# Folding the attention gate and both top-2 softmax weights into the probability matrix of a hand-synchronised gated cross-attention and FFN kernel

A Trainium2 kernel in raw Bass, reviewed for correctness before it was run.

## The reference

~~~python
import numpy as np
import jax
import jax.numpy as jnp
def _softmax(x, axis=-1):
    return jax.nn.softmax(x, axis=axis)
def _gelu(x):
    return jax.nn.gelu(x, approximate=True)
def _silu(x):
    return jax.nn.silu(x)
def _sigmoid(x):
    return jax.nn.sigmoid(x)
def _layernorm(x, axis=-1, eps=1e-05):
    m = jnp.mean(x, axis=axis, keepdims=True)
    v = jnp.var(x, axis=axis, keepdims=True)
    return (x - m) / jnp.sqrt(v + eps)
def _scatter_add(tgt, idx, src, axis=0):
    return tgt.at[idx].add(src)
def _segment_sum(src, seg, n):
    return jax.ops.segment_sum(src, seg, n)
kernel_name = 'mk_flamingo_gated_d1_seqx_r8_09de60'
def setup_inputs(seed: int=0):
    np.random.seed(seed)
    _w = jnp.asarray
    def _rec_inputs():
        import jax
        import jax.numpy as jnp
        _rk = jax.random.key(seed)
        x = -0.000125 + 0.9999 * jax.random.normal(jax.random.fold_in(_rk, 1), (8, 256, 256), jnp.float32)
        _lenS = 256 - jax.random.randint(jax.random.fold_in(_rk, 7), (8,), 0, max(1, 256 // 4) + 1, jnp.int32)
        _lenS2 = 64 - jax.random.randint(jax.random.fold_in(_rk, 8), (8,), 0, max(1, 64 // 4) + 1, jnp.int32)
        _ctx_2048P = jax.random.normal(jax.random.fold_in(_rk, 11), (8, 16, 256), jnp.float32)
        _ctx_2048c = jax.random.dirichlet(jax.random.fold_in(_rk, 511), 0.3 * jnp.ones((16,), jnp.float32), (8, 64))
        _ctx_2048t = jnp.einsum('bsk,bkd->bsd', _ctx_2048c, _ctx_2048P)
        _ctx_2048t = _ctx_2048t * jax.lax.rsqrt(jnp.mean(jnp.square(_ctx_2048t)) + 1e-12) * 0.953939
        ctx_2048 = 0.00222621 + 0.99962 * (_ctx_2048t + 0.3 * jax.random.normal(jax.random.fold_in(_rk, 611), (8, 64, 256), jnp.float32))
        itok_Sx4_0_63 = jax.random.randint(jax.random.fold_in(_rk, 12), (256, 4), 0, 64, jnp.int32)
        _g = jax.random.normal(jax.random.fold_in(_rk, 9001), (2, 1), jnp.float32)
        _g = jnp.sign(_g) * jnp.maximum(jnp.abs(_g), 1.0) + (_g == 0) * 1.0
        g_xattn = _g[0]
        g_ffn = _g[1]
        return (x, ctx_2048, itok_Sx4_0_63, g_xattn, g_ffn)
    x, ctx_2048, itok_Sx4_0_63, g_xattn, g_ffn = _rec_inputs()
    def _L0_xattn_setup():
        import math
        import jax, jax.numpy as jnp
        import numpy as np
        B, S, D, N, K, TOPK = (4, 512, 256, 64, 4, 2)
        key = jax.random.key(seed)
        k0, k1, k2, k3, k4 = jax.random.split(key, 5)
        token_states = jax.random.normal(k0, (B, S, D), dtype=jnp.float32)
        set_states = jax.random.normal(k1, (B, N, D), dtype=jnp.float32)
        desc_router = jax.random.normal(k2, (N, D), dtype=jnp.float32)
        token_to_sets = jax.random.randint(k3, (S, K), 0, N)
        bound = 1.0 / math.sqrt(D)
        W_q = jax.random.uniform(k4, (D, D), jnp.float32, -bound, bound)
        b_q = jnp.zeros((D,), jnp.float32)
        return {'token_states': token_states, 'set_states': set_states, 'desc_router': desc_router, 'W_q': W_q, 'b_q': b_q, 'token_to_sets': token_to_sets}
    _L0_xattn_all = _L0_xattn_setup()
    _L0_xattn_in = {k: v for k, v in _L0_xattn_all.items() if k in ('desc_router', 'W_q', 'b_q')}
    del _L0_xattn_all
    def _L0_ffn_setup():
        import jax, jax.numpy as jnp
        import numpy as np
        BLOCK_SIZE = 32
        HIDDEN_SIZE = 256
        MLP_DIM = 2048
        NVFP4_LUT = jnp.array([0.0, 0.5, 1.0, 1.5, 2.0, 3.0, 4.0, 6.0, 0.0, -0.5, -1.0, -1.5, -2.0, -3.0, -4.0, -6.0], dtype=jnp.float32)
        def dequant_nvfp4(W_packed, scales, block=BLOCK_SIZE):
            N = W_packed.shape[0]
            low = W_packed & 15
            high = W_packed >> 4 & 15
            idx = jnp.stack([low, high], axis=-1).reshape(N, -1)
            vals = NVFP4_LUT[idx]
            K = vals.shape[1]
            vals = vals.reshape(N, K // block, block) * scales[:, :, None]
            return vals.reshape(N, K)
        key = jax.random.key(seed)
        ks = jax.random.split(key, 7)
        x = jax.random.normal(ks[0], (4, 32, HIDDEN_SIZE), dtype=jnp.float32)
        gate_W_packed = jax.random.randint(ks[1], (MLP_DIM, HIDDEN_SIZE // 2), 0, 32, dtype=jnp.int32)
        gate_scales = jax.random.uniform(ks[2], (MLP_DIM, HIDDEN_SIZE // BLOCK_SIZE), dtype=jnp.float32) * 0.1 + 0.001
        up_W_packed = jax.random.randint(ks[3], (MLP_DIM, HIDDEN_SIZE // 2), 0, 32, dtype=jnp.int32)
        up_scales = jax.random.uniform(ks[4], (MLP_DIM, HIDDEN_SIZE // BLOCK_SIZE), dtype=jnp.float32) * 0.1 + 0.001
        down_W_packed = jax.random.randint(ks[5], (HIDDEN_SIZE, MLP_DIM // 2), 0, 32, dtype=jnp.int32)
        down_scales = jax.random.uniform(ks[6], (HIDDEN_SIZE, MLP_DIM // BLOCK_SIZE), dtype=jnp.float32) * 0.1 + 0.001
        return {'x': x, 'gate_W_packed': gate_W_packed, 'gate_scales': gate_scales, 'up_W_packed': up_W_packed, 'up_scales': up_scales, 'down_W_packed': down_W_packed, 'down_scales': down_scales}
    _L0_ffn_all = _L0_ffn_setup()
    _L0_ffn_in = {k: v for k, v in _L0_ffn_all.items() if k in ('gate_W_packed', 'gate_scales', 'up_W_packed', 'up_scales', 'down_W_packed', 'down_scales')}
    del _L0_ffn_all
    return {'x': x, 'ctx_2048': ctx_2048, 'itok_Sx4_0_63': itok_Sx4_0_63, 'g_xattn': g_xattn, 'g_ffn': g_ffn, 'L0_xattn_desc_router': _L0_xattn_in['desc_router'], 'L0_xattn_W_q': _L0_xattn_in['W_q'], 'L0_xattn_b_q': _L0_xattn_in['b_q'], 'L0_ffn_gate_W_packed': _L0_ffn_in['gate_W_packed'], 'L0_ffn_gate_scales': _L0_ffn_in['gate_scales'], 'L0_ffn_up_W_packed': _L0_ffn_in['up_W_packed'], 'L0_ffn_up_scales': _L0_ffn_in['up_scales'], 'L0_ffn_down_W_packed': _L0_ffn_in['down_W_packed'], 'L0_ffn_down_scales': _L0_ffn_in['down_scales']}
def reference(x, ctx_2048, itok_Sx4_0_63, g_xattn, g_ffn, L0_xattn_desc_router, L0_xattn_W_q, L0_xattn_b_q, L0_ffn_gate_W_packed, L0_ffn_gate_scales, L0_ffn_up_W_packed, L0_ffn_up_scales, L0_ffn_down_W_packed, L0_ffn_down_scales):
    import jax
    import jax.numpy as jnp
    def _L0_xattn_ref(token_states, set_states, desc_router, W_q, b_q, token_to_sets):
        import math
        import jax, jax.numpy as jnp
        import numpy as np
        B, S, D, N, K, TOPK = (4, 512, 256, 64, 4, 2)
        batch, seq_len, d = token_states.shape
        num_sets = set_states.shape[1]
        scale = 1.0 / math.sqrt(d)
        q = jnp.einsum('bsd,ed->bse', token_states, W_q) + b_q
        scores = jnp.einsum('bse,ne->bsn', q, desc_router) * scale
        valid = token_to_sets >= 0
        mask = ((token_to_sets[:, :, None] == jnp.arange(num_sets)[None, None, :]) & valid[:, :, None]).any(axis=1)
        neg_inf = jnp.array(-jnp.inf, scores.dtype)
        scores = jnp.where(mask[None, :, :], scores, neg_inf)
        topk_vals, topk_idx = jax.lax.top_k(scores, TOPK)
        b_i = jnp.arange(batch)[:, None, None]
        s_i = jnp.arange(seq_len)[None, :, None]
        scores = jnp.full_like(scores, neg_inf).at[b_i, s_i, topk_idx].set(topk_vals)
        weights = jax.nn.softmax(scores, axis=-1)
        return jnp.einsum('bsn,bnd->bsd', weights, set_states)
    def _L0_ffn_ref(x, gate_W_packed, gate_scales, up_W_packed, up_scales, down_W_packed, down_scales):
        import jax, jax.numpy as jnp
        import numpy as np
        BLOCK_SIZE = 32
        HIDDEN_SIZE = 256
        MLP_DIM = 2048
        NVFP4_LUT = jnp.array([0.0, 0.5, 1.0, 1.5, 2.0, 3.0, 4.0, 6.0, 0.0, -0.5, -1.0, -1.5, -2.0, -3.0, -4.0, -6.0], dtype=jnp.float32)
        def dequant_nvfp4(W_packed, scales, block=BLOCK_SIZE):
            N = W_packed.shape[0]
            low = W_packed & 15
            high = W_packed >> 4 & 15
            idx = jnp.stack([low, high], axis=-1).reshape(N, -1)
            vals = NVFP4_LUT[idx]
            K = vals.shape[1]
            vals = vals.reshape(N, K // block, block) * scales[:, :, None]
            return vals.reshape(N, K)
        B, S, H = x.shape
        xt = x.reshape(B * S, H)
        Wg = dequant_nvfp4(gate_W_packed, gate_scales)
        Wu = dequant_nvfp4(up_W_packed, up_scales)
        Wd = dequant_nvfp4(down_W_packed, down_scales)
        gate = jnp.einsum('th,nh->tn', xt, Wg)
        up = jnp.einsum('th,nh->tn', xt, Wu)
        gelu = jnp.tanh(0.7978845608028654 * (gate + 0.044715 * gate ** 3)) * gate * 0.5 + gate * 0.5
        inter = gelu * up
        out = jnp.einsum('tn,hn->th', inter, Wd)
        return out.reshape(B, S, H)
    x = x + jnp.tanh(g_xattn[0]) * _L0_xattn_ref(_layernorm(x, axis=-1), ctx_2048, L0_xattn_desc_router, L0_xattn_W_q, L0_xattn_b_q, itok_Sx4_0_63)
    x = x + jnp.tanh(g_ffn[0]) * _L0_ffn_ref(_layernorm(x, axis=-1), L0_ffn_gate_W_packed, L0_ffn_gate_scales, L0_ffn_up_W_packed, L0_ffn_up_scales, L0_ffn_down_W_packed, L0_ffn_down_scales)
    return x
_drawn_inputs = setup_inputs
def setup_inputs(seed=0):
    import zlib
    import numpy as np
    out = dict(_drawn_inputs(seed))
    spreads = {'L0_xattn_b_q': (0.0, 0.1)}
    factors = {}
    for name, (base, spread) in spreads.items():
        noise = np.random.default_rng([zlib.crc32(name.encode()), seed]).standard_normal(out[name].shape)
        drawn = base * np.exp(spread * noise) if base else spread * noise
        out[name] = jnp.asarray(drawn.astype(out[name].dtype))
    for name, factor in factors.items():
        out[name] = (out[name] * factor).astype(out[name].dtype)
    return out
~~~

## The kernel before

This version passed the check below.

Parts that the change does not touch are left out, as marked.

~~~python
from contextlib import ExitStack
import concourse.bass as bass
from concourse import mybir
ALU = mybir.AluOpType
ACT = mybir.ActivationFunctionType
AXIS = mybir.AxisListType
F32 = mybir.dt.float32
F32R = mybir.dt.float32r
BF16 = mybir.dt.bfloat16
I32 = mybir.dt.int32
U32 = mybir.dt.uint32
U8 = mybir.dt.uint8
F8E5 = mybir.dt.float8e5
P = 128
LN_EPS = 1e-5
MASKED = -3.0e38
GELU_CUBIC = 0.044715
GELU_SCALE = 0.7978845608028654
LOW_NIBBLES = 0x0F0F0F0F
CODE_BITS = 0x8E8E8E8E - (1 << 32)
FP4_SHIFT = 16384.0
def build_program(
# ... lines 23 to 38 left out
):
    BATCH, SEQ, D = x.shape
    SETS = ctx_sets.shape[1]
    PICKS = token_sets.shape[1]
    MLP = gate_packed.shape[0]
    KT = D // P
    HALVES = SEQ // P
    CB = 2
    CHUNKS = BATCH // CB
    ST = SEQ
    TOK = CB * ST
    UNITS = MLP // P
    STEPS = CHUNKS * UNITS
    PAIRS = UNITS // 2
    GROUPS = PAIRS // 2
    BLK = 32
    SEGS = 6
    CODES = SEGS * P
    NB = 2 * P // BLK
    GU = 4 * P
    RING = 2
    GU_RING = 3
    LAG = 2
    SCORE_SCALE = float(D) ** -0.5
# ... lines 63 to 66 left out
    AT_OUT = (12, 15)
# ... lines 68 to 74 left out
    with ExitStack() as stack:
        def sb(name, shape, dt=F32):
            return stack.enter_context(nc.sbuf_tensor(name, shape, dt))
        def psum(name, shape):
            return stack.enter_context(nc.psum_tensor(name, shape, F32))
        def sem(name):
            return stack.enter_context(nc.semaphore(name))
        x_sb = sb("x_sb", [P, BATCH, HALVES * D])
        ctx_sb = sb("ctx_sb", [SETS, BATCH, D])
        tok_sb = sb("tok_sb", [P, HALVES, PICKS], I32)
        router_sb = sb("router_sb", [SETS, D])
        wq_mean = sb("wq_mean", [P, KT])
        wq_mean_neg = sb("wq_mean_neg", [P, KT])
        bq_sb = sb("bq_sb", [P, KT])
        router_t = sb("router_t", [P, KT, SETS])
        score_w = sb("score_w", [P, KT, SETS])
        iota_i = sb("iota_i", [P, SETS], I32)
        iota_f = sb("iota_f", [P, SETS])
        allowed = sb("allowed", [P, HALVES, SETS])
        score_bias = sb("score_bias", [P, HALVES, SETS])
        gates_in = sb("gates_in", [P, 2])
        gates = sb("gates", [P, 2])
        half_gate = sb("half_gate", [P, 1])
        ident = sb("ident", [P, P])
        minus_half = sb("minus_half", [P, HALVES])
        stats_1 = sb("stats_1", [P, CB, HALVES, 6])
        moments_1 = sb("moments_1", [P, CB, HALVES, 2])
        var_1 = sb("var_1", [P, CB, HALVES])
        rstd_1 = sb("rstd_1", [P, CB, HALVES])
        stats_2 = sb("stats_2", [P, CB, HALVES, 6])
        moments_2 = sb("moments_2", [P, CB, HALVES, 2])
        var_2 = sb("var_2", [P, CB, HALVES])
        rstd_2 = sb("rstd_2", [P, CB, HALVES])
        x_t = sb("x_t", [P, CB, KT, ST])
        normed = sb("normed", [P, CB, HALVES, D])
        scores = sb("scores", [P, CB, HALVES, SETS])
        top8 = sb("top8", [P, CB, HALVES, 8])
        top8_at = sb("top8_at", [P, CB, HALVES, 8], U32)
        top2_at = sb("top2_at", [P, CB, HALVES, 2])
        lead = sb("lead", [P, CB, HALVES])
        lead_tanh = sb("lead_tanh", [P, CB, HALVES])
        ratio = sb("ratio", [P, CB, HALVES])
        first_weight = sb("first_weight", [P, CB, HALVES])
        second = sb("second", [P, CB, HALVES, SETS])
        probs = sb("probs", [P, CB, HALVES, SETS])
        probs_t = sb("probs_t", [SETS, CB, ST])
        out_t = sb("out_t", [P, KT, TOK])
        packed = sb("packed", [P, 2, 2, CODES], I32)
        scales_sb = sb("scales_sb", [P, PAIRS, SEGS, NB])
        code_bytes = sb("code_bytes", [P, 2, CODES // 4], I32)
        nibbles = sb("nibbles", [P, 2, CODES // 4], I32)
        code_bits = sb("code_bits", [P, 2, 2 * CODES // 4], I32)
        w_nat = sb("w_nat", [P, 2, 2 * CODES])
        w_hi = sb("w_hi", [P, UNITS, CODES], F32R)
        w_lo = sb("w_lo", [P, UNITS, CODES], F32R)
        xt_hi = sb("xt_hi", [P, 2, KT, TOK], F32R)
        xt_lo = sb("xt_lo", [P, 2, KT, TOK], F32R)
        act = sb("act", [P, RING, TOK])
        half_gu = sb("half_gu", [P, RING, TOK])
        wq_sb = half_gu[:, 0, :].rearrange("p (k d) -> p k d", k=KT)
        bq_wide = half_gu[:, 1, 0:KT * P].rearrange("p (k e) -> p k e", k=KT)
        hits = act[:, 0, :].rearrange("p (k h n) -> p k h n", k=PICKS, h=HALVES)
        warm_src = act[:, 1, 0:P].bitcast(BF16)
        act_hi = sb("act_hi", [P, RING, TOK], F32R)
        act_lo = sb("act_lo", [P, RING, TOK], F32R)
        gu_ps = psum("gu_ps", [P, GU_RING, TOK])
        acc_ps = psum("acc_ps", [P, KT, TOK])
        att_ps = psum("att_ps", [P, CB, TOK])
        dec_ps = psum("dec_ps", [P, GU])
        x_loaded = [sem(f"x_loaded{b}") for b in range(CB)]
# ... lines 145 to 171 left out
        scaled = sem("scaled")
        tile_turned = sem("tile_turned")
        hi_stored = sem("hi_stored")
        lo_stored = sem("lo_stored")
        attn = sem("attn")
        var_1_ready = sem("var_1_ready")
        rstd_1_ready = sem("rstd_1_ready")
        x_turned = sem("x_turned")
        x_t_copied = sem("x_t_copied")
        scores_done = sem("scores_done")
        scores_read = sem("scores_read")
        lead_ready = sem("lead_ready")
        ratio_ready = sem("ratio_ready")
        lead_tanh_ready = sem("lead_tanh_ready")
        probs_ready = sem("probs_ready")
        probs_turned = sem("probs_turned")
        probs_copied = sem("probs_copied")
        attended = sem("attended")
        var_2_ready = sem("var_2_ready")
        rstd_2_ready = sem("rstd_2_ready")
        normed_ready = sem("normed_ready")
        ln2_turned = sem("ln2_turned")
        xt_hi_ready = sem("xt_hi_ready")
        xt_lo_ready = sem("xt_lo_ready")
        gate_done = sem("gate_done")
# ... lines 197 to 215 left out
        def tile_after_gate(n):
            return tile_of(n + 2) if n % 2 == 1 and n + 2 < UNITS else None
        def tile_after_up(n):
            return tile_of(n + 2) if n % 2 == 0 and n + 2 < UNITS else None
        def tile_after_down(n):
            return down_tile_of(n + 2) if n % 2 == 1 and n + 2 < UNITS else None
        block = stack.enter_context(nc.Block())
        @block.sync
        def _(sp):
            def load_x(b0, b1, done):
                sp.dma_start(x_sb[:, b0:b1, :], x_v[:, b0:b1, :]).then_inc(done, 16)
            def load_rows(g, m):
                sp.dma_start(packed[:, g % 2, :, m * 2 * P:(m + 1) * 2 * P],
# ... lines 229 to 238 left out
            sp.dma_start(bq_sb[:, :], b_q.rearrange("(k p) -> p k", p=P),
                         allow_slow_non_contiguous=True).then_inc(small_loaded, 16)
            for i, g in enumerate((g_xattn, g_ffn)):
                sp.dma_start(gates_in[:, i:i + 1],
                             g.rearrange("(a b) -> a b", a=1).to_broadcast([P, 1])).then_inc(small_loaded, 16)
# ... lines 244 to 258 left out
            for b in range(BATCH):
                sp.wait_ge(out_ready, b + 1)
                sp.dma_start(out_v[:, b, :], x_sb[:, b, :]).then_inc(stored, 16)
            sp.wait_ge(stored, 16 * BATCH)
        @block.gpsimd
        def _(pool):
            pool.memset(warm_src[:, :], 0.0).then_inc(warm_made, 1)
            pool.memset(ident[:, :], 0.0).then_inc(ident_made, 1)
            pool.iota(iota_i[:, :], [[1, SETS]], base=0, channel_multiplier=0).then_inc(iota_made, 1)
            pool.wait_ge(ident_made, 1)
            pool.affine_select(out=ident[:, :], in_=ident[:, :], compare_op=ALU.not_equal, fill=1.0, base=0,
# ... lines 270 to 285 left out
            def scale_rows_of(r, i):
# ... lines 287 to 296 left out
                pool.tensor_tensor(w_nat[:, r % 2, i * GU:(i + 1) * GU].rearrange("p (b k) -> p b k", k=BLK // 2),
                                   codes, s, ALU.mult).then_inc(scaled, 1)
            def scale_down_of(r):
                codes = code_bits[:, r % 2, :].bitcast(F8E5).rearrange("p (i w) -> p i w", i=2)[:, :, GU:CODES].rearrange(
# ... lines 301 to 303 left out
                pool.tensor_tensor(w_nat[:, r % 2, 2 * GU:3 * GU].rearrange("p (i b k) -> p i b k", i=2, k=BLK // 2),
                                   codes, s, ALU.mult).then_inc(scaled, 1)
            def low_part(s):
                pool.wait_ge(inter_hi, s + 1)
# ... lines 308 to 314 left out
            pool.wait_ge(mask_made, 1)
            pool.tensor_tensor(hits[:, 0:2], hits[:, 0:2], hits[:, 2:4], ALU.add).then_inc(mask_made, 1)
            pool.wait_ge(mask_made, 2)
            pool.tensor_tensor(allowed[:, :, :], hits[:, 0], hits[:, 1], ALU.add).then_inc(mask_made, 1)
            root_1(1)
            scale_rows_of(0, 0)
# ... lines 321 to 342 left out
        def _(sc):
# ... lines 344 to 358 left out
                r, t = divmod(k, 3)
                sc.wait_ge(tile_turned, k + 1)
                if t < 2:
                    sc.activation(w_hi[:, 2 * r + t, 0:GU], dec_ps[:, :], ACT.Copy, scale=FP4_SHIFT).then_inc(hi_stored, 1)
                else:
                    sc.activation(w_hi[:, 2 * r:2 * r + 2, GU:CODES], dec_ps[:, :].rearrange("p (v w) -> p v w", v=2),
                                  ACT.Copy, scale=FP4_SHIFT).then_inc(hi_stored, 1)
            def half_of(b):
                return att_ps[:, b % CB, :].rearrange("p (k t) -> p k t", k=KT)
            def x_t_out(b):
                sc.wait_ge(x_turned, b + 1)
                sc.activation(x_t[:, b % CB, :, :], half_of(b), ACT.Copy).then_inc(x_t_copied, 1)
            def ratio_out(b):
                sc.wait_ge(lead_ready, b + 1)
                sc.activation(ratio[:, b % CB, :], lead[:, b % CB, :], ACT.Exp).then_inc(ratio_ready, 1)
                sc.activation(lead_tanh[:, b % CB, :], lead[:, b % CB, :], ACT.Tanh, scale=-0.5).then_inc(lead_tanh_ready, 1)
            def probs_out(b):
                sc.wait_ge(probs_turned, b + 1)
                sc.activation(probs_t[:, b % CB, :], att_ps[0:SETS, b % CB, 0:ST], ACT.Copy).then_inc(probs_copied, 1)
            def ln2_high(b):
                sc.wait_ge(ln2_turned, b + 1)
                at = b % CB * ST
                sc.activation(xt_hi[:, b // CB % 2, :, at:at + ST], half_of(b), ACT.Copy).then_inc(xt_hi_ready, 1)
            def acc_out(c, slices):
                sc.wait_ge(down_done, UNITS * (c + 1))
                if c > 0:
                    sc.wait_ge(out_turned, CB * c)
                for a in slices:
                    sc.activation(out_t[:, a, :], acc_ps[:, a, :], ACT.Copy, scale=gates[:, 1:2]).then_inc(acc_copied, 1)
            def square(s):
                sc.wait_ge(gate_done, s + 1)
                if s >= RING:
                    sc.wait_ge(inter_lo, s - RING + 1)
                sc.activation(act[:, s % RING, :], gu_ps[:, 2 * s % GU_RING, :], ACT.Square)
                if s >= RING:
                    sc.wait_ge(inter_done, s - RING + 1)
                sc.activation(half_gu[:, s % RING, :], gu_ps[:, 2 * s % GU_RING, :], ACT.Copy, scale=0.5).then_inc(halved, 1)
            def tanh(s):
                sc.wait_ge(cubic_done, s + 1)
# ... lines 398 to 403 left out
                sc.activation(act_hi[:, s % RING, :], act[:, s % RING, :], ACT.Copy).then_inc(inter_hi, 1)
            sc.wait_ge(router_turned, 1)
            sc.activation(router_t[:, :, :], acc_ps[:, 0, 0:KT * SETS].rearrange("p (k n) -> p k n", k=KT),
                          ACT.Copy).then_inc(router_copied, 1)
            x_t_out(0)
            sc.wait_ge(score_w_done, 1)
            sc.activation(score_w[:, :, :], acc_ps[:, 1, 0:KT * SETS].rearrange("p (k n) -> p k n", k=KT),
                          ACT.Copy, scale=SCORE_SCALE).then_inc(score_w_copied, 1)
            sc.wait_ge(small_loaded, 16 * 3)
            sc.activation(gates[:, :], gates_in[:, :], ACT.Tanh).then_inc(gates_ready, 1)
            compact(0)
            x_t_out(1)
            ratio_out(0)
            compact(1)
            probs_out(0)
            ratio_out(1)
            probs_out(1)
            tile_high(0)
            ln2_high(0)
            tile_high(1)
            ln2_high(1)
            tile_high(2)
            compact(2)
            for c in range(CHUNKS):
                for n in range(UNITS):
                    s = c * UNITS + n
                    if c == 0 and n > 0 and tile_after_down(n - 1) is not None:
                        tile_high(tile_after_down(n - 1))
                    square(s)
                    if c == 0 and tile_after_gate(n) is not None:
                        tile_high(tile_after_gate(n))
                    if s >= 1:
                        high_part(s - 1)
                    for b in next_sequences(c, n, SCORE):
                        x_t_out(b)
                    for b in next_sequences(c, n, PICK):
                        ratio_out(b)
                    for b in next_sequences(c, n, ATTEND):
                        probs_out(b)
                    for b in next_sequences(c, n, SPLIT_HI):
                        ln2_high(b)
                    tanh(s)
                    if c == 0 and tile_after_up(n) is not None:
                        tile_high(tile_after_up(n))
                    if c == 0 and n % 2 == 1 and (n + 5) // 2 < PAIRS:
                        compact((n + 5) // 2)
                    if c > 0 and n == LAG - 1:
                        acc_out(c - 1, range(KT))
            high_part(STEPS - 1)
            acc_out(CHUNKS - 1, range(KT - 1))
        @block.vector
        def _(dve):
            reached = {}
            def mark(done, ins):
                reached[done] = len(reached) + 1
                ins.then_inc(attn, 1)
            def after(done):
                dve.wait_ge(attn, reached[done])
            def half(b, h):
                return x_sb[:, b, h * D:(h + 1) * D]
            def input_stats(b):
                if b < CB:
# ... lines 466 to 470 left out
                for h in range(HALVES):
                    mark(("stats", b, h), dve.bn_stats(stats_1[:, b % CB, h, :], half(b, h)))
            def input_variance(b):
                for h in range(HALVES):
                    after(("stats", b, h))
                    mark(("moments", b, h), dve.bn_aggr(moments_1[:, b % CB, h, :], stats_1[:, b % CB, h, :]))
                after(("moments", b, HALVES - 1))
                dve.tensor_scalar(var_1[:, b % CB, :], moments_1[:, b % CB, :, 1], LN_EPS, None,
                                  ALU.add).then_inc(var_1_ready, 1)
            def read_scores(b):
                q = b % CB
                dve.wait_ge(scores_done, b + 1)
                dve.wait_ge(rstd_1_ready, b + 1)
                for h in range(HALVES):
                    i = dve.scalar_tensor_tensor(scores[:, q, h, :], att_ps[:, q, h * SETS:(h + 1) * SETS],
                                                 rstd_1[:, q, h:h + 1], score_bias[:, h, :], ALU.mult, ALU.add)
                i.then_inc(scores_read, 1)
            def find_top(b):
                q = b % CB
                dve.wait_ge(scores_read, b + 1)
                for h in range(HALVES):
                    i = dve.max(top8[:, q, h, :], scores[:, q, h, :])
                mark(("top8", b), i)
            def find_lead(b):
                q = b % CB
                after(("top8", b))
                dve.tensor_tensor(lead[:, q, :], top8[:, q, :, 1], top8[:, q, :, 0], ALU.subtract).then_inc(lead_ready, 1)
            def find_where(b):
                q = b % CB
                for h in range(HALVES):
                    i = dve.max_index(top8_at[:, q, h, :], top8[:, q, h, :], scores[:, q, h, :])
                mark(("top8_at", b), i)
                after(("top8_at", b))
                mark(("top2_at", b), dve.tensor_copy(top2_at[:, q, :, :], top8_at[:, q, :, 0:2]))
            def spread(b):
                q = b % CB
                dve.wait_ge(ratio_ready, b + 1)
                after(("top2_at", b))
                for h in range(HALVES):
                    mark(("second", b, h), dve.tensor_scalar(second[:, q, h, :], iota_f[:, :], top2_at[:, q, h, 1:2],
                                                             ratio[:, q, h:h + 1], ALU.is_equal, ALU.mult))
                for h in range(HALVES):
                    after(("second", b, h))
                    i = dve.scalar_tensor_tensor(probs[:, q, h, :], iota_f[:, :], top2_at[:, q, h, 0:1],
                                                 second[:, q, h, :], ALU.is_equal, ALU.add)
                i.then_inc(probs_ready, 1)
            def weigh(b):
                q = b % CB
                dve.wait_ge(lead_tanh_ready, b + 1)
                mark(("first_weight", b), dve.tensor_scalar(first_weight[:, q, :], lead_tanh[:, q, :], 1.0,
                                                            half_gate[:, 0:1], ALU.add, ALU.mult))
            def add_attention(b):
                q = b % CB
                dve.wait_ge(attended, b + 1)
                after(("first_weight", b))
                for h in range(HALVES):
                    mark(("x_updated", b, h), dve.scalar_tensor_tensor(
                        half(b, h), att_ps[:, q, h * D:(h + 1) * D], first_weight[:, q, h:h + 1], half(b, h),
                        ALU.mult, ALU.add))
            def update_stats(b):
                q = b % CB
                for h in range(HALVES):
                    after(("x_updated", b, h))
                    mark(("stats_2", b, h), dve.bn_stats(stats_2[:, q, h, :], half(b, h)))
            def update_variance(b):
                q = b % CB
                for h in range(HALVES):
                    after(("stats_2", b, h))
                    mark(("moments_2", b, h), dve.bn_aggr(moments_2[:, q, h, :], stats_2[:, q, h, :]))
                after(("moments_2", b, HALVES - 1))
                dve.tensor_scalar(var_2[:, q, :], moments_2[:, q, :, 1], LN_EPS, None, ALU.add).then_inc(var_2_ready, 1)
            def normalise(b):
                q = b % CB
                dve.wait_ge(rstd_2_ready, b + 1)
                if b >= CB:
                    dve.wait_ge(ln2_turned, b - CB + 1)
                for h in range(HALVES):
                    dve.tensor_scalar(normed[:, q, h, :].rearrange("p (i j) -> p i j", i=2),
                                      half(b, h).rearrange("p (j i) -> p i j", i=2),
                                      moments_2[:, q, h, 0:1], rstd_2[:, q, h:h + 1],
                                      ALU.subtract, ALU.mult).then_inc(normed_ready, 1)
            def ln2_low(b):
                dve.wait_ge(xt_hi_ready, b + 1)
                at = b % CB * ST
                dve.tensor_tensor(xt_lo[:, b // CB % 2, :, at:at + ST],
                                  att_ps[:, b % CB, :].rearrange("p (k t) -> p k t", k=KT),
                                  xt_hi[:, b // CB % 2, :, at:at + ST].bitcast(F32), ALU.subtract).then_inc(xt_lo_ready, 1)
            def add_output(b):
                dve.wait_ge(out_turned, b + 1)
                dve.tensor_tensor(x_sb[:, b, :], att_ps[:, b % CB, :], x_sb[:, b, :], ALU.add).then_inc(out_ready, 1)
            def unpack(r, stage):
                both = nibbles[:, :, :].rearrange("p i w -> p (i w)")
                words = code_bytes[:, r % 2, :]
                if stage == 0:
                    dve.wait_ge(compacted, r + 1)
                    if r > 0:
                        dve.wait_ge(unpacked, r)
                    dve.tensor_scalar(nibbles[:, 0, :], words, LOW_NIBBLES, None, ALU.bitwise_and)
                    dve.tensor_scalar(nibbles[:, 1, :], words, 4, LOW_NIBBLES,
                                      ALU.logical_shift_right, ALU.bitwise_and).then_inc(lined_up, 1)
# ... lines 571 to 580 left out
            def tile_low(k):
                r, t = divmod(k, 3)
                dve.wait_ge(hi_stored, k + 1)
                if t < 2:
                    dve.scalar_tensor_tensor(w_lo[:, 2 * r + t, 0:GU], dec_ps[:, :], FP4_SHIFT,
                                             w_hi[:, 2 * r + t, 0:GU].bitcast(F32), ALU.mult,
                                             ALU.subtract).then_inc(lo_stored, 1)
                else:
                    dve.scalar_tensor_tensor(w_lo[:, 2 * r:2 * r + 2, GU:CODES],
                                             dec_ps[:, :].rearrange("p (v w) -> p v w", v=2), FP4_SHIFT,
                                             w_hi[:, 2 * r:2 * r + 2, GU:CODES].bitcast(F32), ALU.mult,
                                             ALU.subtract).then_inc(lo_stored, 1)
            def cubic(s):
                dve.wait_ge(halved, s + 1)
                a = act[:, s % RING, :]
                dve.scalar_tensor_tensor(a, a, 1.0 / GELU_CUBIC, half_gu[:, s % RING, :], ALU.add,
                                         ALU.mult).then_inc(cubic_done, 1)
            def gate_up(s):
                dve.wait_ge(up_done, s + 1)
                dve.wait_ge(cubic_done, s + 1)
                h = half_gu[:, s % RING, :]
                dve.tensor_tensor(h, gu_ps[:, (2 * s + 1) % GU_RING, :], h, ALU.mult).then_inc(gated_up, 1)
            def combine(s):
                dve.wait_ge(tanh_done, s + 1)
                dve.wait_ge(gated_up, s + 1)
                a = act[:, s % RING, :]
                dve.scalar_tensor_tensor(a, a, 1.0, half_gu[:, s % RING, :], ALU.add, ALU.mult).then_inc(inter_done, 1)
            dve.wait_ge(wq_loaded, 16)
            mark("wq_mean", dve.tensor_reduce(wq_mean[:, :], wq_sb[:, :, :], AXIS.X, ALU.add))
            after("wq_mean")
            mark("wq_mean_neg", dve.tensor_scalar(wq_mean_neg[:, :], wq_mean[:, :], -1.0 / D, None, ALU.mult))
            after("wq_mean_neg")
            for e in range(KT):
                dve.tensor_scalar(wq_sb[:, e, :], wq_sb[:, e, :], wq_mean_neg[:, e:e + 1], None,
                                  ALU.add).then_inc(wq_centered, 1)
            input_stats(0)
            dve.wait_ge(iota_made, 1)
            dve.wait_ge(tokens_loaded, 16)
            dve.tensor_tensor(hits[:, :, :, :], tok_sb[:, :, :].rearrange("p h k -> p k h").unsqueeze(3)
                              .to_broadcast([P, PICKS, HALVES, SETS]),
                              iota_i[:, :].unsqueeze(1).unsqueeze(1).to_broadcast([P, PICKS, HALVES, SETS]),
                              ALU.is_equal).then_inc(mask_made, 1)
            input_variance(0)
            mark("iota_f", dve.tensor_copy(iota_f[:, :], iota_i[:, :]))
            input_stats(1)
            dve.wait_ge(mask_made, 3)
            dve.tensor_scalar(allowed[:, :, :], allowed[:, :, :], 0.5, MASKED, ALU.is_lt, ALU.mult).then_inc(mask_made, 1)
            dve.wait_ge(mask_made, 4)
            dve.wait_ge(bias_done, 1)
            cb = acc_ps[:, 1, KT * SETS:(KT + 1) * SETS].unsqueeze(1).to_broadcast([P, HALVES, SETS])
            mark("score_bias", dve.scalar_tensor_tensor(score_bias[:, :, :], cb, SCORE_SCALE, allowed[:, :, :],
                                                        ALU.mult, ALU.add))
            after("score_bias")
            read_scores(0)
            find_top(0)
            find_lead(0)
            find_where(0)
            dve.wait_ge(gates_ready, 1)
            mark("half_gate", dve.tensor_scalar(half_gate[:, :], gates[:, 0:1], 0.5, None, ALU.mult))
            spread(0)
            for stage in range(3):
                unpack(0, stage)
            after("half_gate")
            weigh(0)
            input_variance(1)
            add_attention(0)
            update_stats(0)
            update_variance(0)
            read_scores(1)
            find_top(1)
            find_lead(1)
            normalise(0)
            find_where(1)
            spread(1)
            tile_low(0)
            ln2_low(0)
            weigh(1)
            unpack(1, 0)
            add_attention(1)
            update_stats(1)
            update_variance(1)
            unpack(1, 1)
            tile_low(1)
            unpack(1, 2)
            normalise(1)
            ln2_low(1)
            tile_low(2)
            for c in range(CHUNKS):
                for n in range(UNITS):
                    s = c * UNITS + n
                    if c == 0 and n > 0 and tile_after_down(n - 1) is not None:
                        tile_low(tile_after_down(n - 1))
                    for b in next_sequences(c, n, SPLIT_LO):
# ... lines 674 to 677 left out
                        update_variance(b)
                    for b in next_sequences(c, n, CENTER):
                        normalise(b)
                    for b in next_sequences(c, n, STATS_1):
                        input_stats(b)
                        input_variance(b)
                    for b in next_sequences(c, n, PICK):
                        read_scores(b)
                        find_top(b)
                        find_lead(b)
                    for b in next_sequences(c, n, WEIGH):
                        find_where(b)
                        spread(b)
                        weigh(b)
                    if c == 0 and n % 2 == 0 and n // 2 + 2 < PAIRS:
                        for stage in range(3):
                            unpack(n // 2 + 2, stage)
                    cubic(s)
                    if c == 0 and tile_after_gate(n) is not None:
                        tile_low(tile_after_gate(n))
                    gate_up(s)
                    combine(s)
                    if c == 0 and tile_after_up(n) is not None:
                        tile_low(tile_after_up(n))
                    if c > 0 and n in AT_OUT:
                        add_output((c - 1) * CB + AT_OUT.index(n))
            dve.wait_ge(down_done, STEPS)
            dve.wait_ge(out_turned, CB * (CHUNKS - 1))
            dve.tensor_scalar(out_t[:, KT - 1, :], acc_ps[:, KT - 1, :], gates[:, 1:2], None,
                              ALU.mult).then_inc(acc_copied, 1)
            for b in range((CHUNKS - 1) * CB, BATCH):
                add_output(b)
        @block.tensor
        def _(pe):
            def warm(times):
                for _ in range(times):
                    pe.matmul(gu_ps[:, 2, 0:256], warm_src[:, 0:P], warm_src[:, :], start=True, stop=True)
            def turn_router():
                pe.wait_ge(ident_made, 2)
                pe.wait_ge(router_loaded, 16)
                for k in range(KT):
                    i = pe.transpose(acc_ps[:, 0, k * SETS:(k + 1) * SETS], router_sb[:, k * P:(k + 1) * P],
                                     ident[0:SETS, 0:SETS])
                i.then_inc(router_turned, 1)
            def fold_router():
                pe.wait_ge(router_copied, 1)
                pe.wait_ge(wq_centered, KT)
                for k in range(KT):
                    for e in range(KT):
                        i = pe.matmul(acc_ps[:, 1, k * SETS:(k + 1) * SETS], wq_sb[:, e, k * P:(k + 1) * P],
                                      router_t[:, e, :], start=(e == 0), stop=(e == KT - 1))
                i.then_inc(score_w_done, 1)
            def fold_bias():
                pe.wait_ge(bq_spread, 1)
                pe.wait_ge(score_w_copied, 1)
                for e in range(KT):
                    i = pe.matmul(acc_ps[:, 1, KT * SETS:(KT + 1) * SETS], bq_wide[:, e, :], router_t[:, e, :],
                                  start=(e == 0), stop=(e == KT - 1))
                i.then_inc(bias_done, 1)
            def turn_x(b):
# ... lines 738 to 744 left out
                for h in range(HALVES):
                    for k in range(KT):
                        at = k * ST + h * P
                        i = pe.transpose(att_ps[:, b % CB, at:at + P],
                                         x_sb[:, b, h * D + k * P:h * D + (k + 1) * P], ident[:, :])
# ... lines 750 to 759 left out
            def turn_probs(b):
                pe.wait_ge(probs_ready, b + 1)
                for h in range(HALVES):
                    i = pe.transpose(att_ps[0:SETS, b % CB, h * P:(h + 1) * P], probs[:, b % CB, h, :], ident[:, :])
# ... lines 764 to 781 left out
            def turn_tile(k):
# ... lines 783 to 793 left out
                i.then_inc(tile_turned, 1)
            def project(c, n, m, into, tok=slice(0, TOK)):
                first, last = True, (KT - 1, 2)
                for k in range(KT):
# ... lines 798 to 802 left out
            def gate(s):
# ... lines 804 to 808 left out
                if s >= 2:
                    pe.wait_ge(gated_up, s - 1)
                project(c, n, 0, gu_ps[:, 2 * s % GU_RING, :]).then_inc(gate_done, 1)
            def up(s):
                c, n = divmod(s, UNITS)
                if s >= 1:
                    pe.wait_ge(halved, s)
                project(c, n, 1, gu_ps[:, (2 * s + 1) % GU_RING, :]).then_inc(up_done, 1)
            def down(s):
                c, n = divmod(s, UNITS)
# ... lines 819 to 832 left out
            def turn_output(b):
# ... lines 834 to 838 left out
                for h in range(HALVES):
                    for a in range(KT):
                        at = h * D + a * P
                        t = (b % CB * HALVES + h) * P
                        i = pe.transpose(att_ps[:, b % CB, at:at + P], out_t[:, a, t:t + P], ident[:, :])
                i.then_inc(out_turned, 1)
            pe.wait_ge(warm_made, 1)
# ... lines 846 to 849 left out
            turn_x(1)
            fold_bias()
            score(0)
            warm(8)
            turn_probs(0)
            attend(0)
            score(1)
            turn_tile(0)
            turn_probs(1)
            attend(1)
            turn_tile(1)
            turn_normed(0)
            first, second_half = slice(0, ST), slice(ST, TOK)
            pe.wait_ge(lo_stored, 1)
            pe.wait_ge(xt_lo_ready, 1)
            project(0, 0, 0, gu_ps[:, 0, :], first)
            turn_normed(1)
            project(0, 0, 1, gu_ps[:, 1, :], first)
            pe.wait_ge(lo_stored, 2)
            project(0, 1, 0, gu_ps[:, 2, :], first)
            turn_tile(2)
            pe.wait_ge(xt_lo_ready, 2)
            project(0, 0, 0, gu_ps[:, 0, :], second_half).then_inc(gate_done, 1)
            project(0, 0, 1, gu_ps[:, 1, :], second_half).then_inc(up_done, 1)
            project(0, 1, 0, gu_ps[:, 2, :], second_half).then_inc(gate_done, 1)
            for c in range(CHUNKS):
                for n in range(UNITS):
                    s = c * UNITS + n
                    if s >= 2:
                        gate(s)
                    if c == 0 and tile_after_gate(n) is not None:
                        turn_tile(tile_after_gate(n))
                    if s >= 1:
                        up(s)
                    if c == 0 and tile_after_up(n) is not None:
                        turn_tile(tile_after_up(n))
                    if s >= LAG:
# ... lines 887 to 895 left out
                    for b in next_sequences(c, n, CENTER):
                        turn_normed(b)
                    if c == 0 and tile_after_down(n) is not None:
                        turn_tile(tile_after_down(n))
                    if c > 0 and n in AT_OUT:
# ... lines 901 to 905 left out
_INS = ["x", "ctx_2048", "itok_Sx4_0_63", "g_xattn", "g_ffn", "L0_xattn_desc_router", "L0_xattn_W_q", "L0_xattn_b_q",
        "L0_ffn_gate_W_packed", "L0_ffn_gate_scales", "L0_ffn_up_W_packed", "L0_ffn_up_scales",
        "L0_ffn_down_W_packed", "L0_ffn_down_scales"]
_OUTS = [((8, 256, 256), "float32")]
def kernel(**inputs):
# ... lines 911 to 916 left out
    for name in _INS:
        a = _np.ascontiguousarray(inputs[name])
        arrays[f"in_{name}_dram"] = a
        args.append(nc.dram_tensor(f"in_{name}_dram", a.shape, _mybir.dt.from_np(a.dtype), kind="ExternalInput").ap())
    for i, (shape, dtype) in enumerate(_OUTS):
        dt = _mybir.dt.from_np(_np.dtype(dtype))
        args.append(nc.dram_tensor(f"out_{i}_dram", shape, dt, kind="ExternalOutput").ap())
# ... lines 924 to 928 left out
~~~

## The change

The two softmax weights of the top-2 selection are both derived from one Tanh of the score gap, already multiplied by the attention gate, so the Exp and its semaphore go away. The probability rows then hold the final weights, built as two one-hot products and one add over both halves. The attention product leaves TensorE already weighted and gated, so the residual update becomes one plain add over the whole 512-wide row instead of two scaled adds.

~~~diff
--- before.py
+++ after.py
@@ -93,9 +93,9 @@
         allowed = sb("allowed", [P, HALVES, SETS])
         score_bias = sb("score_bias", [P, HALVES, SETS])
         gates_in = sb("gates_in", [P, 2])
         gates = sb("gates", [P, 2])
-        half_gate = sb("half_gate", [P, 1])
+        half_gate = sb("half_gate", [P, 2])
         ident = sb("ident", [P, P])
         minus_half = sb("minus_half", [P, HALVES])
         stats_1 = sb("stats_1", [P, CB, HALVES, 6])
         moments_1 = sb("moments_1", [P, CB, HALVES, 2])
@@ -112,11 +112,12 @@
         top8_at = sb("top8_at", [P, CB, HALVES, 8], U32)
         top2_at = sb("top2_at", [P, CB, HALVES, 2])
         lead = sb("lead", [P, CB, HALVES])
         lead_tanh = sb("lead_tanh", [P, CB, HALVES])
-        ratio = sb("ratio", [P, CB, HALVES])
-        first_weight = sb("first_weight", [P, CB, HALVES])
+        w_first = sb("w_first", [P, CB, HALVES])
+        w_second = sb("w_second", [P, CB, HALVES])
         second = sb("second", [P, CB, HALVES, SETS])
+        first = sb("first", [P, CB, HALVES, SETS])
         probs = sb("probs", [P, CB, HALVES, SETS])
         probs_t = sb("probs_t", [SETS, CB, ST])
         out_t = sb("out_t", [P, KT, TOK])
         packed = sb("packed", [P, 2, 2, CODES], I32)
@@ -180,9 +181,8 @@
         x_t_copied = sem("x_t_copied")
         scores_done = sem("scores_done")
         scores_read = sem("scores_read")
         lead_ready = sem("lead_ready")
-        ratio_ready = sem("ratio_ready")
         lead_tanh_ready = sem("lead_tanh_ready")
         probs_ready = sem("probs_ready")
         probs_turned = sem("probs_turned")
         probs_copied = sem("probs_copied")
@@ -367,11 +367,10 @@
                 return att_ps[:, b % CB, :].rearrange("p (k t) -> p k t", k=KT)
             def x_t_out(b):
                 sc.wait_ge(x_turned, b + 1)
                 sc.activation(x_t[:, b % CB, :, :], half_of(b), ACT.Copy).then_inc(x_t_copied, 1)
-            def ratio_out(b):
+            def lead_out(b):
                 sc.wait_ge(lead_ready, b + 1)
-                sc.activation(ratio[:, b % CB, :], lead[:, b % CB, :], ACT.Exp).then_inc(ratio_ready, 1)
                 sc.activation(lead_tanh[:, b % CB, :], lead[:, b % CB, :], ACT.Tanh, scale=-0.5).then_inc(lead_tanh_ready, 1)
             def probs_out(b):
                 sc.wait_ge(probs_turned, b + 1)
                 sc.activation(probs_t[:, b % CB, :], att_ps[0:SETS, b % CB, 0:ST], ACT.Copy).then_inc(probs_copied, 1)
@@ -412,12 +411,12 @@
             sc.wait_ge(small_loaded, 16 * 3)
             sc.activation(gates[:, :], gates_in[:, :], ACT.Tanh).then_inc(gates_ready, 1)
             compact(0)
             x_t_out(1)
-            ratio_out(0)
+            lead_out(0)
             compact(1)
             probs_out(0)
-            ratio_out(1)
+            lead_out(1)
             probs_out(1)
             tile_high(0)
             ln2_high(0)
             tile_high(1)
@@ -436,9 +435,9 @@
                         high_part(s - 1)
                     for b in next_sequences(c, n, SCORE):
                         x_t_out(b)
                     for b in next_sequences(c, n, PICK):
-                        ratio_out(b)
+                        lead_out(b)
                     for b in next_sequences(c, n, ATTEND):
                         probs_out(b)
                     for b in next_sequences(c, n, SPLIT_HI):
                         ln2_high(b)
@@ -501,37 +500,33 @@
                     i = dve.max_index(top8_at[:, q, h, :], top8[:, q, h, :], scores[:, q, h, :])
                 mark(("top8_at", b), i)
                 after(("top8_at", b))
                 mark(("top2_at", b), dve.tensor_copy(top2_at[:, q, :, :], top8_at[:, q, :, 0:2]))
-            def spread(b):
-                q = b % CB
-                dve.wait_ge(ratio_ready, b + 1)
-                after(("top2_at", b))
-                for h in range(HALVES):
-                    mark(("second", b, h), dve.tensor_scalar(second[:, q, h, :], iota_f[:, :], top2_at[:, q, h, 1:2],
-                                                             ratio[:, q, h:h + 1], ALU.is_equal, ALU.mult))
-                for h in range(HALVES):
-                    after(("second", b, h))
-                    i = dve.scalar_tensor_tensor(probs[:, q, h, :], iota_f[:, :], top2_at[:, q, h, 0:1],
-                                                 second[:, q, h, :], ALU.is_equal, ALU.add)
-                i.then_inc(probs_ready, 1)
             def weigh(b):
                 q = b % CB
                 dve.wait_ge(lead_tanh_ready, b + 1)
-                mark(("first_weight", b), dve.tensor_scalar(first_weight[:, q, :], lead_tanh[:, q, :], 1.0,
-                                                            half_gate[:, 0:1], ALU.add, ALU.mult))
+                dve.tensor_scalar(w_second[:, q, :], lead_tanh[:, q, :], -1.0, half_gate[:, 1:2], ALU.add, ALU.mult)
+                mark(("weights", b), dve.tensor_scalar(w_first[:, q, :], lead_tanh[:, q, :], 1.0, half_gate[:, 0:1],
+                                                       ALU.add, ALU.mult))
+            def spread(b):
+                q = b % CB
+                after(("weights", b))
+                for h in range(HALVES):
+                    mark(("second", b, h), dve.tensor_scalar(second[:, q, h, :], iota_f[:, :], top2_at[:, q, h, 1:2],
+                                                             w_second[:, q, h:h + 1], ALU.is_equal, ALU.mult))
+                for h in range(HALVES):
+                    mark(("first", b, h), dve.tensor_scalar(first[:, q, h, :], iota_f[:, :], top2_at[:, q, h, 0:1],
+                                                            w_first[:, q, h:h + 1], ALU.is_equal, ALU.mult))
+                after(("first", b, HALVES - 1))
+                dve.tensor_tensor(probs[:, q, :, :], first[:, q, :, :], second[:, q, :, :], ALU.add).then_inc(probs_ready, 1)
             def add_attention(b):
                 q = b % CB
                 dve.wait_ge(attended, b + 1)
-                after(("first_weight", b))
-                for h in range(HALVES):
-                    mark(("x_updated", b, h), dve.scalar_tensor_tensor(
-                        half(b, h), att_ps[:, q, h * D:(h + 1) * D], first_weight[:, q, h:h + 1], half(b, h),
-                        ALU.mult, ALU.add))
+                mark(("x_updated", b), dve.tensor_tensor(x_sb[:, b, :], att_ps[:, q, :], x_sb[:, b, :], ALU.add))
             def update_stats(b):
                 q = b % CB
-                for h in range(HALVES):
-                    after(("x_updated", b, h))
+                after(("x_updated", b))
+                for h in range(HALVES):
                     mark(("stats_2", b, h), dve.bn_stats(stats_2[:, q, h, :], half(b, h)))
             def update_variance(b):
                 q = b % CB
                 for h in range(HALVES):
@@ -635,14 +630,15 @@
             find_top(0)
             find_lead(0)
             find_where(0)
             dve.wait_ge(gates_ready, 1)
-            mark("half_gate", dve.tensor_scalar(half_gate[:, :], gates[:, 0:1], 0.5, None, ALU.mult))
+            for i, factor in enumerate((0.5, -0.5)):
+                mark(("half_gate", i), dve.tensor_scalar(half_gate[:, i:i + 1], gates[:, 0:1], factor, None, ALU.mult))
+            after(("half_gate", 1))
+            weigh(0)
             spread(0)
             for stage in range(3):
                 unpack(0, stage)
-            after("half_gate")
-            weigh(0)
             input_variance(1)
             add_attention(0)
             update_stats(0)
             update_variance(0)
@@ -650,12 +646,12 @@
             find_top(1)
             find_lead(1)
             normalise(0)
             find_where(1)
+            weigh(1)
             spread(1)
             tile_low(0)
             ln2_low(0)
-            weigh(1)
             unpack(1, 0)
             add_attention(1)
             update_stats(1)
             update_variance(1)
@@ -686,10 +682,10 @@
                         find_top(b)
                         find_lead(b)
                     for b in next_sequences(c, n, WEIGH):
                         find_where(b)
+                        weigh(b)
                         spread(b)
-                        weigh(b)
                     if c == 0 and n % 2 == 0 and n // 2 + 2 < PAIRS:
                         for stage in range(3):
                             unpack(n // 2 + 2, stage)
                     cubic(s)
@@ -858,16 +854,16 @@
             turn_probs(1)
             attend(1)
             turn_tile(1)
             turn_normed(0)
-            first, second_half = slice(0, ST), slice(ST, TOK)
+            first_half, second_half = slice(0, ST), slice(ST, TOK)
             pe.wait_ge(lo_stored, 1)
             pe.wait_ge(xt_lo_ready, 1)
-            project(0, 0, 0, gu_ps[:, 0, :], first)
+            project(0, 0, 0, gu_ps[:, 0, :], first_half)
             turn_normed(1)
-            project(0, 0, 1, gu_ps[:, 1, :], first)
+            project(0, 0, 1, gu_ps[:, 1, :], first_half)
             pe.wait_ge(lo_stored, 2)
-            project(0, 1, 0, gu_ps[:, 2, :], first)
+            project(0, 1, 0, gu_ps[:, 2, :], first_half)
             turn_tile(2)
             pe.wait_ge(xt_lo_ready, 2)
             project(0, 0, 0, gu_ps[:, 0, :], second_half).then_inc(gate_done, 1)
             project(0, 0, 1, gu_ps[:, 1, :], second_half).then_inc(up_done, 1)
~~~

## The check

The check is the build for the chip, then a run in the instruction-level simulator with its race detector on. The run must end, and the outputs must be finite and agree with the reference within bounds. The ways it can end:

A. it passes
B. a data race: two accesses to the same memory (SBUF, PSUM or DRAM) that nothing orders, a PSUM bank conflict among them
C. a semaphore race: a wait that different increments can meet, or an increment or clear that is not ordered with a wait and can change what the wait sees
D. deadlock or hang: instructions wait on each other for ever, whether the build finds the cycle, the simulator stops, or the run times out
E. NaN or inf turns up in an output or on the way
F. wrong values: finite, but they differ from the reference by more than the check allows
G. a read of memory that was never written or still holds another tile's data, or an access out of bounds
H. the build refuses the kernel: no space, an operand or instruction that the hardware rules do not allow, or a check of the builder such as low-precision accumulation
I. the chip stops the program with an error

## The review, before the run

**Algebra.** `lead` is top2 − top1, at most 0, and `lead_tanh` is t = tanh(−lead/2).
- `w_first` = (t + 1)·0.5g, which is g·sigmoid(−lead).
- `w_second` = (t − 1)·(−0.5g) = 0.5g(1 − t), which is g·sigmoid(lead).
- These are the reference's two weights times tanh(g_xattn). `add_attention` no longer scales, so the gate is applied exactly once.
- Cancellation in 1 − t costs about 1e-7 absolute, which is harmless. With only one distinct set, lead is about −3e38, the Tanh argument is a finite 1.5e38, t = 1 and `w_second` = 0.

**Waits inside VectorE.** `mark` numbers each `attn` increment in trace order, so waiting for a later mark covers earlier ones.
- `spread` lost its waits on `ratio_ready` and `top2_at`. It now waits for `("weights", b)`. At all three call sites the order is `find_where`, `weigh`, `spread`, so `top2_at` has a smaller number and is covered.
- The `w_second` write has no increment of its own. It precedes the marked `w_first` write on the same in-order engine. `read_scores` and `find_top` already rely on this pattern by signalling only the last of two instructions.
- `after(("first", b, HALVES - 1))` covers both `first` halves and both `second` halves before the `probs` add.
- Both `half_gate` columns are written before `after(("half_gate", 1))`, and `weigh(0)` follows it.
- `update_stats` waits for the new key `("x_updated", b)`, which `add_attention` now marks. No shown line still uses the three-part key, `ratio` or `first_weight`.

**Reuse across b and b+2.**
- `w_first`, `w_second`, `first` and `second` are touched only by VectorE. Later marks are waited on before slot q is rewritten, for example `("x_updated", b)` and `("top8", b+2)`.
- `lead`: ScalarE's Tanh reads it, and VectorE waits for `lead_tanh_ready` in `weigh(b)` before `find_lead(b+2)`. The removed Exp was the only other reader.
- `lead_tanh`: `lead_out(b+2)` needs `lead_ready` from `find_lead(b+2)`, which follows `weigh(b)` on VectorE.
- `probs`: `turn_probs(b)` reads it, and `add_attention(b)` waits for `attended` before `spread(b+2)`. This is unchanged.

**PSUM.** `att_ps[:, q, :]` is 512 fp32, one bank. `add_attention` reads it after `attended`, and `turn_normed` overwrites it only after `normed_ready`, which VectorE raises later. The add takes one PSUM operand, and `add_output` already uses the same shapes: [P, 512] against [P, HALVES·D].

**Deadlock.** `weigh(b)` waits on the same `lead_out(b)` that the old `spread(b)` waited on through `ratio_ready`, at the same point of the VectorE stream. `lead_out(1)` follows `probs_out(0)`, which needs `probs_ready` = 1 from `spread(0)`, and that is issued earlier. No new cycle appears. `lead_tanh_ready` gets one increment per b against a wait for b + 1.

**Names.** The tensor `first` is captured by the nested `spread`. The visible VectorE body never assigns that name. `project` assigns its own local `first`, and the slices became `first_half` at every visible use. A hidden line still using an old name is a small risk.

**Space, the least trusted place.** `first` adds 2·2·64·4 = 1024 bytes per partition and `half_gate` adds 4. The visible tensors sum to 211,192 bytes. The largest are `w_hi` and `w_lo` at 49,152 each, `x_sb` at 16,384, and `packed` and `w_nat` at 12,288 each. The Trainium skill's SBUF page gives about 208 KiB usable, which is 212,992 bytes. Padding each small tensor to 32 bytes adds roughly 300, leaving about 1.5 KB. A coarser 128-byte padding would overflow, so the margin is real but thin.

**Operands.** The immediate-plus-[P,1]-scalar `tensor_scalar` form was used by the old `weigh`. `first`, `w_first` and `w_second` are fully written before any read.

Chances: A 91%, B 2%, C 1%, D 1%, E 0.5%, F 1.5%, G 0.5%, H 2%, I 0.5%.

Forecast: A

## The result

The version passed the check. It also gave the right result on a Trainium2 chip.

## An earlier try

An earlier version of this change failed with a data race:

~~~text
RaceCondition: Single-core race (core 0)
READ(w_second) without proper synchronization with prior op WRITE(w_second) which is DVE instruction #26, but this READ is only synchronized with DVE instructions through #25.
Prior Instruction I-1228 : DVE TensorScalarPtr wait:S[lead_tanh_ready]>=1 out=[dt.float32@w_second_set:[[4, 128], [1, 2]]] in=[dt.float32@lead_tanh_set:[[4, 128], [1, 2]], -1, dt.float32@half_gate_set+1:[[2, 128], [1, 1]]] op0=AluOpType.add reverse0=False op1=AluOpType.mult reverse1=False apply_transpose=False is_tensor_scalar_addr=False is_scalar_tensor_tensor=False is_tensor_tensor_scan=False negate_second_output=False 
Current Instruction I-1231 : DVE TensorScalarPtr wait:S[attn]>=15 out=[dt.float32@second_set:[[256, 128], [1, 64]]] in=[dt.float32@iota_f_set:[[64, 128], [1, 64]], dt.float32@top2_at_set+1:[[8, 128], [1, 1]], dt.float32@w_second_set:[[4, 128], [1, 1]]] op0=AluOpType.is_equal reverse0=False op1=AluOpType.mult reverse1=False apply_transpose=False is_tensor_scalar_addr=False is_scalar_tensor_tensor=False is_tensor_tensor_scan=False negate_second_output=False  update:S[attn]++1
~~~

From that version to this one:

~~~diff
--- before.py
+++ after.py
@@ -625,21 +625,21 @@
             cb = acc_ps[:, 1, KT * SETS:(KT + 1) * SETS].unsqueeze(1).to_broadcast([P, HALVES, SETS])
             mark("score_bias", dve.scalar_tensor_tensor(score_bias[:, :, :], cb, SCORE_SCALE, allowed[:, :, :],
                                                         ALU.mult, ALU.add))
             after("score_bias")
             read_scores(0)
             find_top(0)
             find_lead(0)
             find_where(0)
             dve.wait_ge(gates_ready, 1)
-            for i, half_of in enumerate((0.5, -0.5)):
-                mark("half_gate", dve.tensor_scalar(half_gate[:, i:i + 1], gates[:, 0:1], half_of, None, ALU.mult))
-            after("half_gate")
+            for i, factor in enumerate((0.5, -0.5)):
+                mark(("half_gate", i), dve.tensor_scalar(half_gate[:, i:i + 1], gates[:, 0:1], factor, None, ALU.mult))
+            after(("half_gate", 1))
             weigh(0)
             spread(0)
             for stage in range(3):
                 unpack(0, stage)
             input_variance(1)
             add_attention(0)
             update_stats(0)
             update_variance(0)
             read_scores(1)
~~~

## Why

The accesses hold because every new value in the weight chain is read behind a wait whose number is right. The earlier try shows how narrow that is.

**The mark numbering.** `mark` sets `reached[done] = len(reached) + 1` and then increments `attn` once. The number equals the semaphore value while every key is new; once a key has been repeated, the numbers of later marks fall short, since `len(reached)` counts distinct keys.

The earlier try marked both `half_gate` columns with the one key `"half_gate"`. The marks in trace order up to there are:
- `wq_mean` and `wq_mean_neg`: 1 and 2
- two stats and two moments for b = 0: 3 to 6
- `iota_f`: 7
- two stats for b = 1: 8 and 9
- `score_bias`: 10
- `top8`, `top8_at` and `top2_at` for b = 0: 11 to 13
- the first `half_gate` column: 14

The second column raised `attn` to 15 and rewrote the entry to 15, but the dictionary stayed at 14 entries. So `("weights", 0)` was also numbered 15, although its own increment brings `attn` to 16.

The tool message agrees. The current instruction carries `wait:S[attn]>=15` and is "only synchronized with DVE instructions through #25", while the `w_second` write is #26. The wait could be met by the second gate column, before either weight was complete. Later numbers would be one short as well.

The passing version uses `("half_gate", i)`. The keys take 14 and 15, `("weights", 0)` takes 16, and the wait matches. The other new keys, `("weights", b)`, `("first", b, h)` and `("x_updated", b)`, carry b, and h where two are marked.

**One mark for two writes.** `w_second` is written without an increment, and `w_first` after it with one. The wait for `("weights", b)` covers both because the unmarked write comes first. Swapping the two while keeping the increment on `w_first` would leave `w_second` uncovered (not run).

**The merged add.** `after(("first", b, HALVES - 1))` waits for the last of four marks, so both `second` halves and both `first` halves are complete before `probs` is written.

**The dropped waits.** `spread` no longer waits for `top2_at` by name. At each call site `find_where`, `weigh` and `spread` run in that order, so the `weights` number is higher than the `top2_at` number. `ratio_ready` has no reader left. `weigh` still waits for `lead_tanh_ready`, which also keeps the Tanh ahead of the next write of that `lead` slot.

**The numbers.** (t + 1)·0.5g and (t − 1)·(−0.5g) are the two softmax weights times the gate. `add_attention` no longer scales, so the gate enters once.

**Space.** `first` adds 1024 bytes per partition. The build accepted it, so the allocation fits.

**Not settled.** How much SBUF is left is not shown. Whether any drawn row had a single distinct set is not shown either.

## On a chip

The version also gave the right result on a Trainium2 chip, so the pass did carry over. A right result there does not by itself show that every wait is sufficient: the Trainium skill's page on VectorE reports measured stale reads between consecutive VectorE instructions with no semaphore. The case for the ordering therefore rests on the code's semaphore waits, the `attn` numbers among them, and on the race detector.

## The review in hindsight

The forecast was right. The deciding steps were the call order `find_where`, `weigh`, `spread`, the unmarked `w_second` write placed before the marked `w_first`, and the wait on the last `first` half.

There is one real gap. The review says "`mark` numbers each `attn` increment in trace order". That is sure to give the semaphore's value only if no key is marked twice, because the number comes from `len(reached)`. The review then notes that "Both `half_gate` columns are written before `after(("half_gate", 1))`", but does not say why the key needs the `i`. The earlier try failed on exactly this. Listing the new keys and checking that each occurs once would have closed the point before any run.

SBUF space was called the least trusted place. The byte sum of 211,192 is correct for the visible tensors, and the build accepted them. The earlier try shows that the numbering of marks deserved that place more.

## What to carry to other kernels

When a helper derives semaphore values from the size of a dictionary, check that every key is marked exactly once. In this helper one repeat of a key leaves that key's own wait right and makes the waits on later marks one short; further repeats widen the shortfall, and a third mark of the same key makes its own wait short too. When one instruction becomes a loop of marked instructions, give each its own key and recount the first wait after it. Where one increment stands for several compute writes of one in-order engine, confirm that it sits on the last of them or on a later compute or drain instruction of that engine; DMA transfers may complete out of issue order, so a later transfer's increment need not stand for an earlier one.
